# A change to a kernel

A Trainium2 kernel in raw Bass. Each change is traced through the code before it is run; then its result is given, and at the end why.

## The inputs

From the reference program:

~~~python
kernel_name = 'mk_adaln_d1_jaxref_r8_7ebc10'
~~~

The reference program's inputs, by name, type and shape:

~~~text
L0_attn_x: float32 [4, 256, 512]
L0_attn_w_qkv: float32 [768, 512]
L0_attn_b_qkv: float32 [768]
L0_attn_w_o: float32 [512, 512]
L0_attn_b_o: float32 [512]
L0_ffn_gate_w: float32 [32, 512]
L0_ffn_expert_w: float32 [32, 512, 512]
L0_ffn_expert_b: float32 [32, 512]
L0_c: float32 [4, 512]
L0_wmod: float32 [512, 3072]
~~~

## The kernel

This version passes the check below. Parts that the changes do not touch are left out, as marked.

~~~python
import concourse.bass as bass
from concourse import mybir
from contextlib import ExitStack
F32 = mybir.dt.float32
BF16 = mybir.dt.bfloat16
I32 = mybir.dt.int32
U32 = mybir.dt.uint32
ALU = mybir.AluOpType
ACT = mybir.ActivationFunctionType
AX = mybir.AxisListType
B, S, D = 4, 256, 512
H, KVH, HD = 32, 8, 16
GROUP = H // KVH
E, TOP = 32, 2
P = 128
KT = D // P
QTS = S // P
T = B * QTS
KV = KVH * HD
QKV = D + 2 * KV
EPS = 1e-5
NMOD = 6
ORDER = [0, 2, 4, 6, 1, 3, 5, 7]
STEPS = T * KVH
SPLITS = [(0, 0), (1, 0), (0, 1)]
CAP = P
PRIM = E * CAP
OVB = (B * S * TOP - 1) // CAP
SLOTS = PRIM + OVB * CAP
BIG = 65536.0
RING = 8
KEPT = 4
C_ID, C_MASK, C_TRI, C_IOTA, C_BASE, C_THR, C_J, C_ROPE = 0, 128, 256, 384, 416, 448, 456, 472
C_END = C_ROPE + QTS * 2 * HD
def unit(n, h):
    t, i = divmod(n, KVH)
    return (t // 2) * 3 * KVH + (i if t % 2 == 0 else KVH + 2 * i + h)
LEAD = KVH + 1
def schedule():
    jobs = [("ln1", 0), ("xh", 0), ("mods", 0), ("ln1", 1), ("xh", 1), ("hT", 0), ("qkv", 0), ("hT", 1), ("bias", 0), ("rope", 0),
            ("split", 0), ("qkv", 1), ("bias", 1)]
    jobs += [("stack", c) for c in range(5)] + [("rope", 1)]
    for n in range(-LEAD, STEPS + 2 * KVH):
        t, s = divmod(n, KVH)
        if n == -LEAD + 2:
            jobs.append(("split", 1))
        if n == -LEAD + 3:
            jobs.append(("mods", 1))
        if n == -LEAD + 5:
            jobs += [("stack", 5 + c) for c in range(5)]
        if 0 <= n < STEPS:
            jobs.append(("probs", n))
        if 0 <= n + LEAD < STEPS:
            jobs.append(("peak", n + LEAD))
            if (n + LEAD) % KVH == KVH - 1:
                jobs.append(("peaks", (n + LEAD) // KVH))
        if n >= 2 and (n - 2) % 4 == 3 and n - 2 < STEPS:
            jobs.append(("pv", (n - 2) // 4))
        for job, lag in (((("hT", 2), ("route", -2)), (("qkv", 2), ("choose", -2)), (("bias", 2), ("sums", -1), ("place", -2)),
                          (("rope", 2), ("norm", -1), ("pos", -2)), (("split", 2), ("wo", -1)), (("stack0", 2), ("x2", -1), ("ln2", -1)),
                          (("stack1", 2), ("ln1", 3), ("h2", -1)), (("xh", 3), ("h2T", -1)))[s]):
            tile = t + lag
            if not 0 <= tile < T or lag == 2 and tile < 2 or lag == 3 and tile < 2:
                continue
            if job.startswith("stack"):
                jobs += [("stack", 5 * tile + c) for c in ((0, 1, 2) if job[-1] == "0" else (3, 4))]
            else:
                jobs.append((job, tile))
    return jobs
def bank_uses(jobs):
    uses, n = {}, 0
    fills = {"hT": ["hT"], "qkv": ["q", "kv"], "stack": ["stack"], "peaks": ["peaks"], "wo": ["wo"], "h2T": ["h2T"], "route": ["gate"], "place": ["rank"]}
    for job, i in jobs:
        for name in ["mcol"] if (job, i) == ("mods", 0) else fills.get(job, []):
            uses[(name, i)] = n
            n += 1
    return uses, n
def program(nc, x, cT, wmod, wqkv, bqkv, wo, bo, gate, ew, eb, const, out):
    JOBS = schedule()
    USES, NUSES = bank_uses(JOBS)
    ctx = ExitStack()
    with ctx:
        def sb(name, shape, dt=F32):
            return ctx.enter_context(nc.sbuf_tensor(name, shape, dt))
        def sem(name):
            return ctx.enter_context(nc.semaphore(name))
        modrow = nc.dram_tensor("modrow", (5, B, D), F32, kind="Internal").ap()
        xs = nc.dram_tensor("xs", (SLOTS, D), F32, kind="Internal").ap()
        ys = nc.dram_tensor("ys", (SLOTS, D), F32, kind="Internal").ap()
        hs = nc.dram_tensor("hs", (T * P, D), F32, kind="Internal").ap()
        ring = sb("ring", [P, RING, KT * D])
        xt = sb("xt", [P, T, D])
        wqkv_sb = sb("wqkv_sb", [P, KT, QKV])
        wo_sb = sb("wo_sb", [P, GROUP, D])
        gate_sb = sb("gate_sb", [P, KT, E])
        bqkv_bc = sb("bqkv_bc", [P, QKV])
        eb_sb = sb("eb_sb", [E, D])
        cst = sb("cst", [P, C_END])
        identB = sb("identB", [P, P], BF16)
        maskB = sb("maskB", [P, P], BF16)
        triB = sb("triB", [P, P], BF16)
        onesB = sb("onesB", [P, P], BF16)
        cT_sb = sb("cT_sb", [P, KT * B])
        sil = sb("sil", [P, 2, KT * B])
        sil8 = sb("sil8", [P, KT, 8, B])
        modcol = sb("modcol", [P, KT, 64])
        bc = sb("bc", [P, 2, 4, D])
        st6 = sb("st6", [P, 2, T, 6])
        mv = sb("mv", [P, 2, T, 2])
        veps = sb("veps", [P, 2, T, 1])
        rstd = sb("rstd", [P, 2, T, 1])
        half = sb("half", [P, 1])
        xh = sb("xh", [P, 2, D])
        hT = sb("hT", [P, 2, KT, P])
        qk = sb("qk", [P, D + KV])
        ra = sb("ra", [P, D + KV])
        rb = sb("rb", [P, D + KV])
        qp = sb("qp", [P, H, 5, HD], BF16)
        kp = sb("kp", [P, KVH, 3, HD], BF16)
        qs = sb("qs", [96, 3, H, P], BF16)
        ks = sb("ks", [96, 2, KVH, S], BF16)
        vz = sb("vz", [P, 2, QTS, KVH, 2 * HD])
        vone = sb("vone", [P, 2, 2 * HD])
        nmax = sb("nmax", [P, 2, KVH, GROUP])
        nrem = sb("nrem", [P, 2, H])
        npart = sb("npart", [P, 3, H], BF16)
        nT = sb("nT", [96, 2, P], BF16)
        pick = sb("pick", [96, H], BF16)
        rbc = sb("rbc", [P, D])
        aT = sb("aT", [P, GROUP * P])
        xg = sb("xg", [P, D])
        t2 = sb("t2", [P, D])
        h2 = sb("h2", [P, 2, D])
        hm = sb("hm", [P, D])
        h2T = sb("h2T", [P, KT * P])
        lg = sb("lg", [P, E])
        top = sb("top", [P, T, 8])
        tid = sb("tid", [P, 8], U32)
        tif = sb("tif", [P, 8])
        dlt = sb("dlt", [P, T])
        ex = sb("ex", [P, T])
        e1 = sb("e1", [P, T])
        cw = sb("cw", [P, TOP, T])
        oh = sb("oh", [P, TOP, T, E])
        cnt = sb("cnt", [P, T, E], BF16)
        cum = sb("cum", [P, T + 1, E], BF16)
        pa = sb("pa", [P, 2, E])
        pp = sb("pp", [P, TOP, E])
        pos = sb("pos", [P, TOP, T])
        posi = sb("posi", [P, TOP, T], I32)
        far = sb("far", [P, TOP, T])
        dsel = sb("dsel", [P, TOP, T])
        posg = sb("posg", [P, TOP, T])
        posgi = sb("posgi", [P, TOP, T], I32)
        ovf = sb("ovf", [P, TOP, T])
        ovi = sb("ovi", [P, TOP, T], I32)
        ones = sb("ones", [P, E])
        nb = sb("nb", [P, E])
        inc = sb("inc", [P, E])
        de = sb("de", [P, 3, E])
        ejf = sb("ejf", [P, OVB + 1])
        ctl = sb("ctl", [P, OVB + 1], I32)
        zero = sb("zero", [P, D // 8])
        modA, modB, rowt, bo_bc = hm, h2T, h2, t2
        spare = wqkv_sb[:, :, :].rearrange("p k n -> p (k n)")
        ohd = spare[:, 0:TOP * T * E].rearrange("p (s t e) -> p s t e", s=TOP, t=T)
        nbm = spare[:, 512:768].rearrange("p (e m) -> p e m", e=E)
        ejm = spare[:, 768:1280].rearrange("p (j e) -> p j e", e=E)
        cm = spare[:, 1280:1536].rearrange("p (t e) -> p t e", t=T)
        cmT = spare[0:E, 1536:1792].rearrange("e (s q) -> e s q", s=2)
        xe = xh[:, :, :]
        xeT = hT[:, :, :, :].rearrange("p s k q -> p s (k q)")
        ye = bc[:, 1, 0:2, :]
        yg = [[rbc[:, :], aT[:, :]], [h2T[:, :], hm[:, :]], [ra[:, 0:D], rb[:, 0:D]], [qk[:, 0:D], t2[:, :]]]
        def bank(name):
            return ctx.enter_context(nc.psum_tensor(name, [P, 512], F32))
        SB = [bank(f"SB{i}") for i in range(2)]
        TB = [bank(f"TB{i}") for i in range(2)]
        OB = bank("OB")
        ZB = bank("ZB")
        GB = [bank(f"GB{i}") for i in range(2)]
        ld_x = [sem(f"ld_x{i}") for i in range(2)]
        ld_c = sem("ld_c")
        ld_const = sem("ld_const")
        ld_wqkv = sem("ld_wqkv")
        ld_bias = sem("ld_bias")
# ... lines 187 to 210 left out
        v_done = sem("v_done")
# ... lines 212 to 222 left out
        causal = sem("causal")
        pv_done = sem("pv_done")
        rbc_done = sem("rbc_done")
        aT_done = sem("aT_done")
# ... lines 227 to 267 left out
        base = cst[:, C_BASE:C_BASE + E]
        rope = cst[:, C_ROPE:C_END].rearrange("p (q s d) -> p q s d", q=QTS, s=2)
        def full(eng, key):
            n = USES[key]
            eng.wait_ge(g_full[n % 2], n // 2 + 1)
            return GB[n % 2]
        def read_signal(key):
            name, i = key
            return {"mcol": (modc_done, 1), "hT": (hT_done, i + 1), "q": (qk_done, 2 * i + 1), "kv": (v_done, i + 1),
                    "stack": (stacked, i + 1), "peaks": (nT_done, i + 1),
                    "wo": (att_done, i + 1), "h2T": (h2T_done, i + 1), "gate": (lg_done, i + 1),
                    "rank": (rank_done, i + 1)}[name]
        KEYS = {n: key for key, n in USES.items()}
        def p_turned(n, k):
            c = n % 4
            at = (2 * (c % 2) + k) * 512
            return ring[:, KEPT + 2 * (n // 4 % 2) + c // 2, at:at + 512]
        block = ctx.enter_context(nc.Block())
        @block.sync
        def _(sp):
            def load_mod(m):
                sp.dma_start(ring[:, m, :], wmod[m]).then_inc(ld_w[m], 16)
# ... lines 290 to 301 left out
            sp.dma_start(xt[:, 2:T, :], x[2 * P:, :].rearrange("(t p) d -> p t d", p=P)).then_inc(ld_x[0], 16)
            sp.dma_start(wo_sb[:, :, :], wo).then_inc(ld_wo, 16)
            sp.dma_start(gate_sb[:, :, :], gate).then_inc(ld_gate, 16)
            sp.dma_start(eb_sb[:, :], eb).then_inc(ld_gate, 16)
# ... lines 306 to 323 left out
            for t in range(T):
                sp.wait_ge(h2_done, t + 1)
                sp.dma_start(hs[t * P:(t + 1) * P, :], h2[:, t % 2, :]).then_inc(st_h[t % 2], 16)
                if t % 2 == 1 and t < T - 1:
                    b = t // 2 + 2
# ... lines 329 to 332 left out
                if t == T - 2:
                    sp.wait_ge(pv_done, STEPS // 4)
                    for e in range(KEPT, RING):
                        sp.dma_start(ring[:, e, :], ew[e]).then_inc(ld_w[e], 16)
# ... lines 337 to 347 left out
            with sp.If(more > 0):
# ... lines 349 to 352 left out
                for t in range(T):
                    if t >= 1:
                        sp.wait_ge(ov_scat, 16 * TOP * t)
                    sp.dma_start(h2[:, 0, :], hs[t * P:(t + 1) * P, :]).then_inc(ov_h, 16)
                sp.wait_ge(ov_scat, 16 * TOP * T)
                sp.wait_ge(y_full, E)
# ... lines 359 to 371 left out
        def _(pe):
            def fill(key):
                n = USES[key]
                if n >= 2:
                    signal, count = read_signal(KEYS[n - 2])
                    pe.wait_ge(signal, count)
                return GB[n % 2]
            def filled(ins, key):
                ins.then_inc(g_full[USES[key] % 2], 1)
            def modulation(ms):
                for m in ms:
                    pe.wait_ge(ld_w[m], 16)
                for k in range(KT):
                    for m in ms:
                        at = 32 * (m % 4)
                        mm = pe.matmul(TB[m // 4][at:at + 32, :],
                                       sil8[:, k, :, :].rearrange("p r b -> p (r b)"),
                                       ring[:, m, k * D:(k + 1) * D], start=(k == 0), stop=(k == KT - 1))
                mm.then_inc(mod_mm, 1)
            pe.wait_ge(ld_const, 16)
            pe.wait_ge(cast_done, 1)
            for job, i in JOBS:
# ... lines 394 to 401 left out
                elif job == "mods":
                    modulation(range(2, NMOD))
                elif job == "hT":
                    bk = fill(("hT", i))
                    pe.wait_ge(xh_done, i + 1)
                    for k in range(KT):
                        mm = pe.transpose(bk[:, k * P:(k + 1) * P], xh[:, i % 2, k * P:(k + 1) * P], ident)
                    filled(mm, ("hT", i))
                elif job == "qkv":
                    bk = fill(("q", i))
                    pe.wait_ge(hT_done, i + 1)
                    if i == 0:
                        pe.wait_ge(ld_wqkv, 16)
                    for k in range(KT):
                        mm = pe.matmul(bk[:, :], hT[:, i % 2, k, :], wqkv_sb[:, k, 0:D], start=(k == 0), stop=(k == KT - 1))
                    filled(mm, ("q", i))
                    bk = fill(("kv", i))
                    for k in range(KT):
                        mm = pe.matmul(bk[:, 0:2 * KV], hT[:, i % 2, k, :], wqkv_sb[:, k, D:QKV],
                                       start=(k == 0), stop=(k == KT - 1))
                    filled(mm, ("kv", i))
# ... lines 423 to 475 left out
                elif job == "pv":
# ... lines 477 to 484 left out
                    for k in range(1 + qt):
                        for bk, rows in ((OB, lambda g: vz[:, b % 2, k, g, :]), (ZB, lambda g: vone[:, g % 2, :])):
                            for c in range(4):
                                g = ORDER[4 * qd + c]
                                at = 32 * (g // 2)
                                mm = pe.matmul(bk[at:at + 32, :], rows(g), p_turned(4 * i + c, k),
                                               start=(qd == 0 and k == 0), stop=(qd == 1 and k == qt), skip_group_check=True)
                    mm.then_inc(pv_done, 1)
                elif job == "wo":
                    bk = fill(("wo", i))
                    pe.wait_ge(aT_done, i + 1)
                    if i == 0:
                        pe.wait_ge(ld_wo, 16)
                    for j in range(GROUP):
                        mm = pe.matmul(bk[:, :], aT[:, j * P:(j + 1) * P], wo_sb[:, j, :], start=(j == 0), stop=(j == GROUP - 1))
                    filled(mm, ("wo", i))
                elif job == "h2T":
                    bk = fill(("h2T", i))
                    pe.wait_ge(h2_done, i + 1)
                    for k in range(KT):
                        mm = pe.transpose(bk[:, k * P:(k + 1) * P], h2[:, i % 2, k * P:(k + 1) * P], ident)
                    filled(mm, ("h2T", i))
                elif job == "route":
                    bk = fill(("gate", i))
                    pe.wait_ge(h2T_done, i + 1)
                    if i == 0:
                        pe.wait_ge(ld_gate, 32)
                    for k in range(KT):
                        mm = pe.matmul(bk[:, 0:E], h2T[:, k * P:(k + 1) * P], gate_sb[:, k, :], start=(k == 0), stop=(k == KT - 1))
                    filled(mm, ("gate", i))
                elif job == "place":
                    bk = fill(("rank", i))
                    pe.wait_ge(cnt_done, i + 1)
# ... lines 518 to 520 left out
            def bias_rows(t):
                pe.wait_ge(cmT_done, t + 1)
                if t >= 2:
                    pe.wait_ge(eb_done, t - 1)
                pe.matmul(GB[t % 2][:, :], cmT[:, t % 2, :], eb_sb[:, :], start=True, stop=True).then_inc(eb_full, 1)
# ... lines 526 to 541 left out
                    if e >= 2:
                        pe.wait_ge(xT_done, e - 1)
                    if e == 0:
                        pe.wait_ge(cmT_done, T)
                    for k in range(KT):
                        mm = pe.transpose(TB[e % 2][:, k * P:(k + 1) * P], xe[:, e % 2, k * P:(k + 1) * P], ident)
                    mm.then_inc(xT_full, 1)
                if e >= 1:
                    f = e - 1
                    r = f % RING
                    pe.wait_ge(ld_w[r], 16 * (f // RING + 1 + (r < NMOD)))
                    pe.wait_ge(xT_done, f + 1)
                    if f >= 2:
                        pe.wait_ge(y_done, f - 1)
                    if f == 0:
                        pe.wait_ge(eb_done, T)
                    for k in range(KT):
                        mm = pe.matmul(GB[f % 2][:, :], xeT[:, f % 2, k * P:(k + 1) * P], ring[:, r, k * D:(k + 1) * D],
                                       start=(k == 0), stop=(k == KT - 1))
                    mm.then_inc(y_full, 1)
            pe.wait_ge(ctl_done, 1)
            more = pe.value_load(ctl[0:1, OVB:OVB + 1], min_val=0, max_val=OVB)
            with pe.If(more > 0):
                pe.wait_ge(y_done, E)
                for j in range(OVB):
                    pe.wait_ge(ov_x, 16 * (j + 1))
                    for k in range(KT):
                        mm = pe.transpose(TB[0][:, k * P:(k + 1) * P], xe[:, 0, k * P:(k + 1) * P], ident)
                    mm.then_inc(ov_xT, 1)
                    pe.wait_ge(ov_w, 16 * (j + 1))
                    pe.wait_ge(ov_xTd, j + 1)
                    if j >= 1:
                        pe.wait_ge(ov_yd, j)
                    for k in range(KT):
                        mm = pe.matmul(GB[0][:, :], xeT[:, 0, k * P:(k + 1) * P], ring[:, 0, k * D:(k + 1) * D],
                                       start=(k == 0), stop=(k == KT - 1))
                    mm.then_inc(ov_y, 1)
        @block.scalar
        def _(act):
            act.wait_ge(ld_c, 16)
            act.activation(sil[:, 0, :], cT_sb[:, :], ACT.Exp, scale=-1.0).then_inc(silu_e, 1)
            for job, i in JOBS:
                if job == "hT":
                    b = i // 2
                    bk = full(act, ("hT", i))
                    act.wait_ge(modc_done, 1)
                    if i >= 2:
                        full(act, ("kv", i - 2))
                    for k in range(KT):
                        ins = act.activation(hT[:, i % 2, k, :], bk[:, k * P:(k + 1) * P], ACT.Identity,
                                             bias=modcol[:, k, b:b + 1], scale=modcol[:, k, 32 + b:33 + b])
                    ins.then_inc(hT_done, 1)
                elif job == "split":
                    act.wait_ge(roped, i + 1)
                    if i >= 1:
                        full(act, ("stack", 5 * i - 1))
                    act.activation(qp[:, :, 2:4, :], rb[:, 0:D].rearrange("p (h o d) -> p h o d", o=1, d=HD).to_broadcast([P, H, 2, HD]),
                                   ACT.Copy)
                    act.activation(kp[:, :, 1, :], rb[:, D:D + KV].rearrange("p (h d) -> p h d", d=HD), ACT.Copy).then_inc(part1, 1)
                elif job == "stack":
                    t, c = divmod(i, 5)
                    rows = full(act, (job, i))[0:96, :].bitcast(BF16)
                    if c < 4:
                        act.activation(qs[:, t % 3, 8 * c:8 * c + 8, :].rearrange("p h q -> p (h q)"), rows, ACT.Copy).then_inc(stacked, 1)
                    else:
                        act.activation(ks[:, t // 2 % 2, :, (t % 2) * P:(t % 2 + 1) * P],
                                       rows.rearrange("p (g q) -> p g q", g=KVH), ACT.Copy).then_inc(stacked, 1)
                elif job == "peaks":
                    bk = full(act, (job, i))
                    act.activation(nT[:, i % 2, :], bk[0:96, 0:P // 2].bitcast(BF16), ACT.Copy).then_inc(nT_done, 1)
                elif job == "probs":
                    for k in range(1 + i // KVH % 2):
                        u = unit(i, k)
                        act.wait_ge(t_full[u % 2], u // 2 + 1)
                        if i // 4 >= 2:
                            act.wait_ge(pv_done, i // 4 - 1)
                        act.activation(p_turned(i, k), TB[u % 2][:, :], ACT.Exp).then_inc(exp_done, 1)
                elif job == "h2T":
                    bk = full(act, ("h2T", i))
                    if i >= 1:
                        full(act, ("gate", i - 1))
                    act.activation(h2T[:, :], bk[:, :], ACT.Copy).then_inc(h2T_done, 1)
            act.wait_ge(dlt_done, 1)
            act.activation(ex[:, :], dlt[:, :], ACT.Exp).then_inc(ex_done, 1)
            for t in range(T):
                act.wait_ge(cmT_full, t + 1)
                if t >= 2:
                    act.wait_ge(eb_full, t - 1)
                act.activation(cmT[:, t % 2, :], TB[t % 2][0:E, 0:P], ACT.Copy).then_inc(cmT_done, 1)
            for e in range(E + 1):
                if e < E:
                    act.wait_ge(xT_full, e + 1)
                    if e >= 2:
                        act.wait_ge(y_full, e - 1)
                    act.activation(xeT[:, e % 2, :], TB[e % 2][:, :], ACT.Copy).then_inc(xT_done, 1)
                if e >= 1:
                    act.wait_ge(y_done, e)
                    act.dma_start(ys[(e - 1) * CAP:e * CAP, :], ye[:, (e - 1) % 2, :]).then_inc(st_y[(e - 1) % 2], 16)
            act.wait_ge(ctl_done, 1)
            more = act.value_load(ctl[0:1, OVB:OVB + 1], min_val=0, max_val=OVB)
            with act.If(more > 0):
                for j in range(OVB):
                    act.wait_ge(ov_xT, j + 1)
                    if j >= 1:
                        act.wait_ge(ov_y, j)
                    act.activation(xeT[:, 0, :], TB[0][:, :], ACT.Copy).then_inc(ov_xTd, 1)
                    act.wait_ge(ov_yd, j + 1)
                    act.dma_start(ys[PRIM + j * CAP:PRIM + (j + 1) * CAP, :], ye[:, 0, :]).then_inc(ov_st, 16)
        @block.gpsimd
        def _(pool):
            pool.memset(half[:, :], -0.5).then_inc(pool_set, 1)
            pool.memset(vz[:, :, :, :, :].rearrange("p b q g c -> p (b q g c)"), 0.0).then_inc(pool_set, 1)
            pool.memset(onesB[:, :], 1.0).then_inc(pool_set, 1)
            pool.memset(cum[:, 0, :], 0.0).then_inc(pool_set, 1)
            pool.memset(zero[:, :], 0.0).then_inc(pool_set, 1)
            pool.memset(ones[:, :], 1.0).then_inc(pool_set, 1)
            pool.memset(vone[:, :, :], 0.0).then_inc(pool_set, 1)
            pool.wait_ge(pool_set, 7)
            for w in range(2):
                pool.memset(vone[:, w, w * HD:(w + 1) * HD], 1.0).then_inc(pool_set, 1)
            pool.wait_ge(pool_set, 9)
            for job, i in JOBS:
                if job == "ln1":
                    pool.wait_ge(stats1, i + 1)
                    pool.tensor_tensor(rstd[:, 0, i, :], veps[:, 0, i, :], half[:, 0:1], ALU.pow).then_inc(rstd1, 1)
                elif job == "rope":
                    pool.wait_ge(qk_done, 2 * (i + 1))
                    if i >= 1:
                        pool.wait_ge(roped, i)
                    pool.tensor_tensor(ra[:, :].rearrange("p (h d) -> p h d", d=HD),
                                       qk[:, :].rearrange("p (h d) -> p h d", d=HD),
                                       rope[:, i % 2, 0:1, :].to_broadcast([P, H + KVH, HD]), ALU.mult).then_inc(ropeA, 1)
                elif job == "probs":
                    qt = i // KVH % 2
                    pool.wait_ge(exp_done, unit(i, qt) + 1)
                    place = p_turned(i, qt).rearrange("p (j q) -> p j q", j=GROUP)
                    pool.affine_select(place, place, pattern=[[0, GROUP], [1, P]], compare_op=ALU.is_ge, fill=0.0, base=0,
                                       channel_multiplier=-1).then_inc(causal, 1)
                elif job == "wo":
                    if i % 2 == 0:
                        pool.wait_ge(ld_bc[i // 2 % 2], 16 * (i // 4 + 1))
                    if i >= 1:
                        pool.wait_ge(x2_done, i)
                    pool.tensor_tensor(xg[:, :], xt[:, i, :], bc[:, i // 2 % 2, 1, :], ALU.add).then_inc(xg_done, 1)
                elif job == "ln2":
                    pool.wait_ge(stats2, i + 1)
                    pool.tensor_tensor(rstd[:, 1, i, :], veps[:, 1, i, :], half[:, 0:1], ALU.pow).then_inc(rstd2, 1)
                elif job == "pos":
                    pool.wait_ge(pos_done, i + 1)
                    if i == 0:
                        pool.wait_ge(st_zero, 16 * (E + OVB))
                    for s in range(TOP):
                        pool.indirect_dma_start(out=xs[0:PRIM, :], in_=h2[:, i % 2, :], in_offset=None,
                                                out_offset=bass.IndirectOffsetOnAxis(ap=posi[:, s, i:i + 1], axis=0),
                                                bounds_check=PRIM - 1, oob_is_err=False).then_inc(scat[i % 2], 16)
            pool.wait_ge(ctl_done, 1)
            more = pool.value_load(ctl[0:1, OVB:OVB + 1], min_val=0, max_val=OVB)
            with pool.If(more > 0):
                pool.wait_ge(ov_zero, 16 * OVB)
                for t in range(T):
                    pool.wait_ge(ov_h, 16 * (t + 1))
                    for s in range(TOP):
                        pool.indirect_dma_start(out=xs, in_=h2[:, 0, :], in_offset=None,
                                                out_offset=bass.IndirectOffsetOnAxis(ap=ovi[:, s, t:t + 1], axis=0),
                                                bounds_check=SLOTS - 1, oob_is_err=False).then_inc(ov_scat, 16)
                pool.wait_ge(ov_st, 16 * OVB)
            for i in range(2):
                pool.wait_ge(st_y[i], 16 * E // 2)
            for t in range(T):
                if t >= 4:
                    pool.wait_ge(out_done, t - 3)
                for s in range(TOP):
                    pool.indirect_dma_start(out=yg[t % 4][s], out_offset=None, in_=ys,
                                            in_offset=bass.IndirectOffsetOnAxis(ap=posgi[:, s, t:t + 1], axis=0),
                                            bounds_check=SLOTS - 1, oob_is_err=False).then_inc(gath[t % 4], 16)
        @block.vector
        def _(dve):
            taken = [0]
            def step(ins):
                taken[0] += 1
                ins.then_inc(dve_step, 1)
                dve.wait_ge(dve_step, taken[0])
            def statistics(ln, i, done):
                step(dve.bn_stats(st6[:, ln, i, :], xt[:, i, :]))
                step(dve.bn_aggr(mv[:, ln, i, :], st6[:, ln, i, :]))
                dve.tensor_scalar(veps[:, ln, i, :], mv[:, ln, i, 1:2], EPS, None, ALU.add).then_inc(done, 1)
            def gate_rows(src, rows, out_rows):
                dve.tensor_scalar(rowt[rows, 1, :], src, 0.0, 2.0, ALU.is_ge, ALU.mult)
                step(dve.tensor_scalar(rowt[rows, 0, :], src, -1.0, 0.25, ALU.mult, ALU.max))
                step(dve.tensor_tensor(rowt[rows, 0, :], rowt[rows, 0, :], src, ALU.max))
                step(dve.scalar_tensor_tensor(out=out_rows, in0=rowt[rows, 1, :], scalar=-1.0, in1=rowt[rows, 0, :],
                                              op0=ALU.add, op1=ALU.mult))
            dve.wait_ge(silu_e, 1)
            step(dve.tensor_scalar(sil[:, 1, :], sil[:, 0, :], 1.0, None, ALU.add))
            step(dve.reciprocal(sil[:, 0, :], sil[:, 1, :]))
            rows = [v.rearrange("p (k b) -> p k b", b=B).unsqueeze(2).to_broadcast([P, KT, 8, B]) for v in (sil[:, 0, :], cT_sb[:, :])]
            dve.tensor_tensor(sil8[:, :, :, :], rows[0], rows[1], ALU.mult).then_inc(silu_done, 1)
            dve.wait_ge(ld_const, 16)
            dve.tensor_copy(identB[:, :], cst[:, C_ID:C_ID + P])
            dve.tensor_copy(maskB[:, :], cst[:, C_MASK:C_MASK + P])
            for w in range(3):
                dve.tensor_copy(pick[32 * w:32 * (w + 1), :], cst[32 * w:32 * (w + 1), C_ID + 32 * w:C_ID + 32 * (w + 1)])
            dve.tensor_copy(triB[:, :], cst[:, C_TRI:C_TRI + P]).then_inc(cast_done, 1)
            for job, i in JOBS:
                if job == "mods" and i == 0:
                    dve.wait_ge(mod_mm, 1)
                    dve.tensor_copy(modA[0:32, :], TB[0][0:32, :])
                    dve.tensor_scalar(modA[32:64, :], TB[0][32:64, :], 1.0, None, ALU.add).then_inc(mod_rows, 1)
                    bk = full(dve, ("mcol", 0))
                    dve.tensor_copy(modcol[:, :, :], bk[:, 0:KT * 64].rearrange("p (k m) -> p k m", k=KT)).then_inc(modc_done, 1)
                elif job == "mods":
                    dve.wait_ge(mod_mm, 2)
                    dve.wait_ge(ld_bias, 32)
                    gate_rows(TB[0][64:96, :], slice(64, 96), modA[64:96, :])
                    dve.tensor_tensor(rowt[64:96, 0, :], modA[64:96, :], bo_bc[64:96, :], ALU.mult)
                    dve.tensor_copy(modA[96:128, :], TB[0][96:128, :])
                    dve.tensor_scalar(modB[0:32, :], TB[1][0:32, :], 1.0, None, ALU.add)
                    gate_rows(TB[1][32:64, :], slice(32, 64), modB[32:64, :])
                    dve.tensor_copy(ejf[:, 0:1], cst[:, 0:1]).then_inc(mod_rows, 1)
                elif job == "ln1":
                    dve.wait_ge(ld_x[min(i, 1)] if i < 2 else ld_x[0], 16 if i < 2 else 32)
                    statistics(0, i, stats1)
                elif job == "xh":
                    dve.wait_ge(rstd1, i + 1)
                    if i >= 2:
                        full(dve, ("hT", i - 2))
                    dve.tensor_scalar(xh[:, i % 2, :], xt[:, i, :], mv[:, 0, i, 0:1], rstd[:, 0, i, :],
                                      ALU.subtract, ALU.mult).then_inc(xh_done, 1)
                elif job == "bias":
                    b, qt = i // 2, i % 2
                    bk = full(dve, ("q", i))
                    if i == 0:
                        dve.wait_ge(ld_bias, 32)
                        dve.wait_ge(pool_set, 9)
                    dve.tensor_tensor(qk[:, 0:D], bk[:, :], bqkv_bc[:, 0:D], ALU.add).then_inc(qk_done, 1)
                    bk = full(dve, ("kv", i))
                    dve.tensor_tensor(qk[:, D:D + KV], bk[:, 0:KV], bqkv_bc[:, D:D + KV], ALU.add).then_inc(qk_done, 1)
                    vp = vz[:, b % 2, qt, :, :].rearrange("p g c -> p (g c)").rearrange("p (a w d) -> p a w d", w=4, d=HD)
                    dve.tensor_tensor(vp[:, :, 0:4:3, :], bk[:, KV:2 * KV].rearrange("p (a w d) -> p a w d", w=2, d=HD),
                                      bqkv_bc[:, D + KV:QKV].rearrange("p (a w d) -> p a w d", w=2, d=HD),
                                      ALU.add).then_inc(v_done, 1)
                elif job == "rope":
                    qt = i % 2
                    dve.wait_ge(qk_done, 2 * (i + 1))
                    if i >= 1:
                        dve.wait_ge(part23, i)
                    pairs = qk[:, :].rearrange("p (h d two) -> p h d two", h=H + KVH, two=2)
                    sin = rope[:, qt, 1:2, :].rearrange("p o (d two) -> p o d two", two=2)
                    turned = rb[:, :].rearrange("p (h d two) -> p h d two", h=H + KVH, two=2)
                    for w in range(2):
                        ins = dve.tensor_tensor(turned[:, :, :, w], pairs[:, :, :, 1 - w],
                                                sin[:, :, :, w].to_broadcast([P, H + KVH, HD // 2]), ALU.mult)
                    step(ins)
                    dve.wait_ge(ropeA, i + 1)
                    dve.tensor_tensor(rb[:, :], rb[:, :], ra[:, :], ALU.add).then_inc(roped, 1)
                elif job == "split":
                    dve.wait_ge(roped, i + 1)
                    dve.wait_ge(part1, i + 1)
                    if i >= 1:
                        full(dve, ("stack", 5 * i - 1))
                    rq = rb[:, 0:D].rearrange("p (h d) -> p h d", d=HD)
                    rk = rb[:, D:D + KV].rearrange("p (h d) -> p h d", d=HD)
                    dve.tensor_tensor(rq, rq, qp[:, :, 2, :], ALU.subtract)
                    step(dve.tensor_tensor(rk, rk, kp[:, :, 1, :], ALU.subtract))
                    dve.tensor_copy(qp[:, :, 0:2, :], rq.unsqueeze(2).to_broadcast([P, H, 2, HD]))
                    step(dve.tensor_copy(kp[:, :, 2, :], rk))
                    dve.tensor_tensor(qp[:, :, 4, :], rq, qp[:, :, 0, :], ALU.subtract)
                    dve.tensor_tensor(kp[:, :, 0, :], rk, kp[:, :, 2, :], ALU.subtract).then_inc(part23, 1)
                elif job == "peak":
                    t, s = divmod(i, KVH)
                    g, qt = ORDER[s], t % 2
                    heads, keys = GROUP // (1 + qt), P * (1 + qt)
                    for hh in range(1 + qt):
                        u = unit(i, hh)
                        dve.wait_ge(s_full[u % 2], u // 2 + 1)
                        dve.tensor_reduce(nmax[:, t % 2, g, hh * heads:(hh + 1) * heads],
                                          SB[u % 2][:, :].rearrange("p (h k) -> p h k", k=keys), AX.X, ALU.max,
                                          negate=True).then_inc(max_done, 1)
                elif job == "peaks":
                    dve.wait_ge(max_done, unit(KVH * i + KVH - 1, i % 2) + 1)
                    if i >= 1:
                        full(dve, ("peaks", i - 1))
                    left = nmax[:, i % 2, :, :].rearrange("p g j -> p (g j)")
                    for w in range(2):
                        step(dve.tensor_copy(npart[:, w, :], left))
                        step(dve.tensor_tensor(nrem[:, w, :], left, npart[:, w, :], ALU.subtract))
                        left = nrem[:, w, :]
                    dve.tensor_copy(npart[:, 2, :], left).then_inc(npart_done, 1)
                elif job == "sums":
                    dve.wait_ge(pv_done, 2 * (i + 1))
                    if i >= 1:
                        dve.wait_ge(aT_done, i)
                    dve.reciprocal(rbc[:, 0:D // 2], ZB[:, 0:D // 2]).then_inc(rbc_done, 1)
                elif job == "norm":
                    step(dve.reciprocal(rbc[:, D // 2:D], ZB[:, D // 2:D]))
                    dve.wait_ge(rbc_done, i + 1)
                    if i >= 1:
                        full(dve, ("wo", i - 1))
                    dve.tensor_tensor(aT[:, :], OB[:, :], rbc[:, :], ALU.mult).then_inc(aT_done, 1)
                elif job == "x2":
                    if i % 2 == 0:
                        dve.wait_ge(ld_bc[i // 2 % 2], 16 * (i // 4 + 1))
                    bk = full(dve, ("wo", i))
                    dve.tensor_tensor(t2[:, :], bk[:, :], bc[:, i // 2 % 2, 0, :], ALU.mult).then_inc(att_done, 1)
                    dve.wait_ge(att_done, i + 1)
                    dve.wait_ge(xg_done, i + 1)
                    dve.tensor_tensor(xt[:, i, :], t2[:, :], xg[:, :], ALU.add).then_inc(x2_done, 1)
                elif job == "ln2":
                    dve.wait_ge(x2_done, i + 1)
                    statistics(1, i, stats2)
                    step(dve.scalar_tensor_tensor(out=hm[:, :], in0=xt[:, i, :], scalar=mv[:, 1, i, 0:1],
                                                  in1=bc[:, i // 2 % 2, 2, :], op0=ALU.subtract, op1=ALU.mult))
                elif job == "h2":
                    dve.wait_ge(rstd2, i + 1)
                    if i >= 2:
                        dve.wait_ge(scat[i % 2], 16 * TOP * (i // 2))
                        dve.wait_ge(st_h[i % 2], 16 * (i // 2))
                        full(dve, ("h2T", i - 2))
                    dve.scalar_tensor_tensor(out=h2[:, i % 2, :], in0=hm[:, :], scalar=rstd[:, 1, i, :],
                                             in1=bc[:, i // 2 % 2, 3, :], op0=ALU.mult, op1=ALU.add).then_inc(h2_done, 1)
                elif job == "choose":
                    bk = full(dve, ("gate", i))
                    dve.tensor_copy(lg[:, :], bk[:, 0:E]).then_inc(lg_done, 1)
                    dve.wait_ge(lg_done, i + 1)
                    step(dve.max(top[:, i, :], lg[:, :]))
                    step(dve.max_index(tid[:, :], top[:, i, :], lg[:, :]))
                    step(dve.tensor_copy(tif[:, :], tid[:, :]))
                    for s in range(TOP):
                        ins = dve.tensor_scalar(oh[:, s, i, :], iota, tif[:, s:s + 1], None, ALU.is_equal)
                    step(ins)
                    dve.tensor_tensor(cnt[:, i, :], oh[:, 0, i, :], oh[:, 1, i, :], ALU.add).then_inc(cnt_done, 1)
                    dve.wait_ge(cnt_done, i + 1)
                    ins = dve.tensor_tensor(cum[:, i + 1, :], cum[:, i, :], cnt[:, i, :], ALU.add)
                    if i == T - 1:
                        ins.then_inc(tot_ready, 1)
                    else:
                        step(ins)
                elif job == "pos":
                    bk = full(dve, ("rank", i))
                    dve.tensor_scalar(pa[:, 0, :], bk[:, 0:E], float(CAP), BIG, ALU.is_ge, ALU.mult)
                    dve.tensor_tensor(pa[:, 1, :], bk[:, 0:E], base, ALU.add).then_inc(rank_done, 1)
                    dve.wait_ge(rank_done, i + 1)
                    step(dve.tensor_tensor(pa[:, 0, :], pa[:, 0, :], pa[:, 1, :], ALU.add))
                    step(dve.tensor_tensor(pp[:, :, :], oh[:, :, i, :], pa[:, 0:1, :].to_broadcast([P, TOP, E]), ALU.mult))
                    step(dve.tensor_reduce(pos[:, :, i], pp[:, :, :], AX.X, ALU.add))
                    dve.tensor_copy(posi[:, :, i], pos[:, :, i]).then_inc(pos_done, 1)
            dve.tensor_tensor(dlt[:, :], top[:, :, 1], top[:, :, 0], ALU.subtract).then_inc(dlt_done, 1)
            dve.wait_ge(ex_done, 1)
            step(dve.tensor_scalar(e1[:, :], ex[:, :], 1.0, None, ALU.add))
            step(dve.reciprocal(cw[:, 0, :], e1[:, :]))
            step(dve.tensor_tensor(cw[:, 1, :], ex[:, :], cw[:, 0, :], ALU.mult))
            for s in range(TOP):
                ins = dve.tensor_tensor(ohd[:, s, :, :], oh[:, s, :, :], cw[:, s, :].unsqueeze(2).to_broadcast([P, T, E]), ALU.mult)
            step(ins)
            dve.tensor_tensor(cm[:, :, :], ohd[:, 0, :, :], ohd[:, 1, :, :], ALU.add).then_inc(cm_done, 1)
            dve.wait_ge(cm_done, 1)
            dve.wait_ge(tot_full, 1)
            step(dve.tensor_tensor(nbm[:, :, :], OB[:, 0:E].unsqueeze(2).to_broadcast([P, E, 8]),
                                   cst[:, C_THR:C_THR + 8].unsqueeze(1).to_broadcast([P, E, 8]), ALU.is_gt))
            step(dve.tensor_reduce(nb[:, :], nbm[:, :, :], AX.X, ALU.add))
            step(dve.tensor_tensor_scan(inc[:, :], ones[:, :], nb[:, :], 0.0, ALU.mult, ALU.add))
            step(dve.tensor_tensor(de[:, 0, :], inc[:, :], nb[:, :], ALU.subtract))
            step(dve.tensor_scalar(de[:, 1, :], de[:, 0, :], float(CAP), PRIM - CAP - BIG, ALU.mult, ALU.add))
# ... lines 905 to 907 left out
            step(ins)
            dve.tensor_scalar(far[:, :, :], pos[:, :, :], BIG, None, ALU.is_ge)
            step(dve.tensor_reduce(dsel[:, :, :], ohd[:, :, :, :], AX.X, ALU.add))
            step(dve.tensor_tensor(dsel[:, :, :], dsel[:, :, :], far[:, :, :], ALU.mult))
            dve.tensor_scalar(ovf[:, :, :], far[:, :, :], -BIG, BIG, ALU.mult, ALU.add)
            step(dve.tensor_tensor(posg[:, :, :], pos[:, :, :], dsel[:, :, :], ALU.add))
            step(dve.tensor_tensor(ovf[:, :, :], ovf[:, :, :], posg[:, :, :], ALU.add))
            dve.tensor_copy(posgi[:, :, :], posg[:, :, :])
# ... lines 916 to 965 left out
def kernel(**inputs):
# ... lines 967 to 970 left out
    arrays = {
# ... lines 972 to 975 left out
        "bqkv": a["L0_attn_b_qkv"],
        "wo": a["L0_attn_w_o"].T.reshape(KVH, GROUP, HD, D).transpose(0, 2, 1, 3).reshape(P, GROUP, D),
        "bo": a["L0_attn_b_o"],
        "gate": a["L0_ffn_gate_w"].T.reshape(KT, P, E).transpose(1, 0, 2),
# ... lines 980 to 985 left out
    args = [nc.dram_tensor(k, v.shape, mybir.dt.from_np(v.dtype), kind="ExternalInput").ap() for k, v in arrays.items()]
    out = nc.dram_tensor("out", (B * S, D), F32, kind="ExternalOutput").ap()
# ... lines 988 to 991 left out
~~~

## The check

Each version is built for the chip and then run in the instruction-level simulator with its race detector on. The run must end, and the outputs must be finite and agree with the reference within bounds. A version can fail by a data race, a semaphore race, a deadlock, NaN or inf, wrong values, a read of memory that it has not written, or a refusal by the build. The simulator fills memory that was never written with NaN and refuses most reads of bytes that still belong to an earlier tile.

## Change 1, to the kernel above

~~~diff
--- before.py
+++ after.py
@@ -56,9 +56,9 @@
                 jobs.append(("peaks", (n + LEAD) // KVH))
         if n >= 2 and (n - 2) % 4 == 3 and n - 2 < STEPS:
             jobs.append(("pv", (n - 2) // 4))
-        for job, lag in (((("hT", 2), ("route", -2)), (("qkv", 2), ("choose", -2)), (("bias", 2), ("sums", -1), ("place", -2)),
-                          (("rope", 2), ("norm", -1), ("pos", -2)), (("split", 2), ("wo", -1)), (("stack0", 2), ("x2", -1), ("ln2", -1)),
-                          (("stack1", 2), ("ln1", 3), ("h2", -1)), (("xh", 3), ("h2T", -1)))[s]):
+        for job, lag in ((("qkv", 2), ("ln2", -2)), (("bias", 2), ("h2", -2)), (("rope", 2), ("sums", -1), ("h2T", -2)),
+                         (("split", 2), ("route", -2)), (("choose", -2), ("stack0", 2), ("norm", -1)), (("stack1", 2), ("ln1", 3)),
+                         (("wo", -1), ("place", -2), ("xh", 3)), (("x2", -1), ("pos", -2), ("hT", 3)))[s]:
             tile = t + lag
             if not 0 <= tile < T or lag == 2 and tile < 2 or lag == 3 and tile < 2:
                 continue
@@ -664,7 +664,7 @@
                 if job == "ln1":
                     pool.wait_ge(stats1, i + 1)
                     pool.tensor_tensor(rstd[:, 0, i, :], veps[:, 0, i, :], half[:, 0:1], ALU.pow).then_inc(rstd1, 1)
-                elif job == "rope":
+                elif job == "bias":
                     pool.wait_ge(qk_done, 2 * (i + 1))
                     if i >= 1:
                         pool.wait_ge(roped, i)
@@ -776,6 +776,8 @@
                     dve.tensor_tensor(qk[:, 0:D], bk[:, :], bqkv_bc[:, 0:D], ALU.add).then_inc(qk_done, 1)
                     bk = full(dve, ("kv", i))
                     dve.tensor_tensor(qk[:, D:D + KV], bk[:, 0:KV], bqkv_bc[:, D:D + KV], ALU.add).then_inc(qk_done, 1)
+                    if i >= 4:
+                        dve.wait_ge(pv_done, 2 * (i - 2))
                     vp = vz[:, b % 2, qt, :, :].rearrange("p g c -> p (g c)").rearrange("p (a w d) -> p a w d", w=4, d=HD)
                     dve.tensor_tensor(vp[:, :, 0:4:3, :], bk[:, KV:2 * KV].rearrange("p (a w d) -> p a w d", w=2, d=HD),
                                       bqkv_bc[:, D + KV:QKV].rearrange("p (a w d) -> p a w d", w=2, d=HD),
~~~

### Trace

1. Hunks in order. (a) The per-step job table in `schedule()` changes, which alters the order on PE, ACT, Pool and DVE and the `GB` bank numbering of `bank_uses`. (b) Pool's `ra = qk * cos` moves from job `rope` to job `bias`. It touches `qk`, `ra`, `qk_done`, `roped`, `ropeA`. (c) DVE's `bias` gains `dve.wait_ge(pv_done, 2 * (i - 2))` for i >= 4, ahead of the `vz` write.

2. Are all tiles still scheduled? T=8, STEPS=64, n runs -9..79. Lag 3 now holds ln1, xh, hT: tile 2 comes at t=-1 (n=-3,-2,-1), before `qkv` 2 at n=0. At n=-9, t=-2 gives hT tile 1, skipped by `lag == 3 and tile < 2`. Lag -2 tile 7 falls at t=9, n=72..79. Nothing is lost or doubled.

3. Bank order in a middle period t: q,kv(t+2), h2T(t-2), gate(t-2), stack×5, peaks(t+1), wo(t-1), rank(t-2), hT(t+3). Each fill waits for the reader two uses back:
 - h2T waits q: `qk_done`, DVE s=1.
 - gate waits kv: `v_done`, same job.
 - first stack waits h2T (ACT, s=2); second waits gate, `lg_done`, from `choose`, listed before `stack0` at s=4.
 - wo waits the last stack; rank waits peaks; both are ACT reads.
 - hT waits wo, `att_done`, from `x2`, listed before `hT` at s=7. Next q waits rank, from `pos`, also earlier; next kv waits hT.
 No reader sits behind its dependent fill.

4. First and last periods. t=-1: hT2 waits stack 9. t=0: stack 10 waits q2, stack 11 waits kv2. t=1: peaks2, wo0, hT4; q3 waits wo0, whose x2(0) is at n=15. t=6: h2T4, gate4, peaks7, wo5, rank4; wo5 waits gate4. t=9: rank7 waits h2T7. All readers precede.

5. `qkv` at s=0 now precedes the `pv` job at s=1. Can DVE overwrite `vz` while PE reads it? For i=4 (b=2, slot 0) the old readers are tiles 0 and 1, pv 0..3; the wait is 2*(4-2)=4. For i=5, slot 1 needs pv 2,3 and the wait is 6. i=7 needs 8 and waits 10. The added line covers it.

6. Does that wait hang? i=4 stands at n=17, and pv (17-2)//4=3 is at n=17, before the pair jobs. PE reaches it needing earlier maxima, ACT exponentials and Pool masks up to probs 15. DVE's `peak` at n=17 precedes its `bias`. Pool's `bias` waits `qk_done`, incremented before the new wait. For i=7, t=5, pv 9 is at n=41, likewise.

7. Pool's move: `ra` is overwritten after `roped >= i`, the last reader. `qk` is rewritten by DVE bias i+1 only after DVE rope i waited `ropeA >= i+1`. In the preamble, Pool bias 1 waits `qk_done >= 4` and `roped >= 1`; DVE rope 0 precedes bias 1. `cst` is loaded, since DVE waited `ld_const` before any `qk_done`.

8. `hm`, `h2`, `bc`: ln2(t-2) fills `hm` at s=0 with a step wait, and h2(t-2) reads it at s=1. h2(i) waits `scat`, `st_h` and full h2T of i-2. The `bc` reload follows `h2_done >= t+1`, with h2(1) at n=25 and its next user, tile 4, at n=46. Two slots suffice though x2 runs ahead, since x2 of batch b+2 waits `ld_bc`. Pool ln2 at s=0 supplies `rstd2` before DVE's h2.

9. `OB`/`ZB`: pv 2t+1 ends at n=8t+9, sums(t) is at n=8t+10, norm(t) at n=8t+12, next pv at n=8t+13. `wo`, which waits `aT_done`, formerly preceded that pv on PE and now follows it. Protection therefore rests on a wait inside left-out lines 477 to 484, which cannot be seen. DVE reaches norm before the pv in job order, so such a wait cannot hang.

10. Stack(t+2) into `qs[(t+2)%3]` replaces tile t-1, whose probs ended at n=8t-1; ACT writes after a later PE fill, and the Trainium skill says matmuls complete in program order. `ks` of the older batch is covered likewise. Peak of tile t+2 starts at n=8t+7, after stack1 at s=5. `hT` waits kv i-2, `xh` waits hT i-2, `aT` waits wo i-1.

11. Weighing: no cycle and no uncovered reuse appears in the printed lines. The riskiest new access is the `vz` write overtaking pv, closed by `dve.wait_ge(pv_done, 2 * (i - 2))`. The residual doubt is the unseen pv wait on `OB`/`ZB`, which would be a race if absent. The forecast is a pass.

Verdict before the run: it passes the check (chance of passing: 82 in 100).

### Result

The version passed the check.

## Why change 1 passed

A near version failed with a data race:

~~~text
RaceCondition: Single-core race (core 0)
WRITE(vz) without proper synchronization with prior op READ(vz) which is PE instruction #884, but this WRITE is only synchronized with PE instructions through #883.
Prior Instruction I-1643 :  PE Matmult wait:S[causal]>=16 out=[dt.float32@OB_set:[[512, 32], [1, 512]]] in=[dt.float32@ring_set+12288:[[16384, 128], [1, 512]], dt.float32@vz_set+32:[[1024, 128], [1, 32]]] start_tensor_calc=False stop_tensor_calc=False tile_size=(128, 32) tile_position=(0, 0) 
[cut]
~~~

From that version to this one:

~~~diff
--- before.py
+++ after.py
@@ -777,4 +777,6 @@
                     bk = full(dve, ("kv", i))
                     dve.tensor_tensor(qk[:, D:D + KV], bk[:, 0:KV], bqkv_bc[:, D:D + KV], ALU.add).then_inc(qk_done, 1)
+                    if i >= 4:
+                        dve.wait_ge(pv_done, 2 * (i - 2))
                     vp = vz[:, b % 2, qt, :, :].rearrange("p g c -> p (g c)").rearrange("p (a w d) -> p a w d", w=4, d=HD)
                     dve.tensor_tensor(vp[:, :, 0:4:3, :], bk[:, KV:2 * KV].rearrange("p (a w d) -> p a w d", w=2, d=HD),
~~~

The riskiest place is the `vz` slot reused by `bias` two batches later. The old table put `qkv` in the s=1 row. For tile 4, `("pv", 3)` was appended at n=17 ahead of that row's pairs, so DVE's `full(dve, ("kv", 4))` followed those matmuls on PE, which complete in program order (skill page on TensorE).

The new table puts `qkv` 4 at n=16, before pv 3, so that wait no longer covers the reads of pv 3.

The message fits exactly. Its read waits `causal>=16` (probs 0 to 15, so pv 3), writes `OB`, and reads `vz_set+32`: slot 0, k=0, g=1. The writer is `bias` 4: only `bias` 0 and 4 write b%2=0, qt=0 in the job loop, and `bias` 0 comes before pv 3. It is "only synchronized with PE instructions through #883", one short of #884.

The near version lacks only `dve.wait_ge(pv_done, 2 * (i - 2))`. For i=4 it waits for 4, hence pv 0 to 3, all readers of that slot. For i=5 and 7 it waits for 6 and 10, where 4 and 8 are needed. Pv 3, 5 and 9 precede `bias` 4, 5 and 7 in job order, so it cannot hang.

The deciding rule comes from code and message: before DVE overwrites bytes that PE matmuls read, its waits must cover the last of those reads, as an increment on that matmul or on a later one does.

On a chip. No chip run of this version is shown, and a pass in the simulator leaves that open.

The trace in hindsight. The forecast was right. Step 5 decided it, naming the `vz` overwrite and the added wait, and step 6 showed that the wait is reachable. Step 4 is false in "q3 waits wo0": q3 is filled at n=8, before wo0 at n=14, and its bank was last used by peaks 1. It is q4, at n=16, that waits for wo0, and x2(0) at n=15 does precede it, so the conclusion stands. Step 9 rested on left-out lines for the `OB`/`ZB` wait before the next pv. The clean run settles that doubt for the simulator.

To carry over. When a reordered job table moves a producer ahead of a consumer on PE, list each buffer whose reuse was protected only because a later wait also covered those earlier matmuls, and check that a wait on the last reader or on a later matmul still covers it.
